# A change to a kernel

A Trainium2 kernel in Tile. Each change is traced through the code before it is run; then its result is given, and at the end why.

## The reference

~~~python
import numpy as np
import jax
import jax.numpy as jnp
def _softmax(x, axis=-1):
    return jax.nn.softmax(x, axis=axis)
def _gelu(x):
    return jax.nn.gelu(x, approximate=True)
def _silu(x):
    return jax.nn.silu(x)
def _sigmoid(x):
    return jax.nn.sigmoid(x)
def _layernorm(x, axis=-1, eps=1e-05):
    m = jnp.mean(x, axis=axis, keepdims=True)
    v = jnp.var(x, axis=axis, keepdims=True)
    return (x - m) / jnp.sqrt(v + eps)
def _scatter_add(tgt, idx, src, axis=0):
    return tgt.at[idx].add(src)
def _segment_sum(src, seg, n):
    return jax.ops.segment_sum(src, seg, n)
kernel_name = 'mk_gnn_ffn_d1_gnn_r8_3a3d5f'
def setup_inputs(seed: int=0):
    np.random.seed(seed)
    _w = jnp.asarray
    def _rec_inputs():
        import jax
        import jax.numpy as jnp
        _gk = jax.random.key(seed)
        x = -0.0003713 + 1 * jax.random.normal(jax.random.fold_in(_gk, 1), (6250, 256), jnp.float32)
        _s = jax.random.randint(jax.random.fold_in(_gk, 2), (50000,), 0, 6250, jnp.int32)
        _d = jax.random.randint(jax.random.fold_in(_gk, 3), (50000,), 0, 6250, jnp.int32)
        _loop = jnp.arange(6250, dtype=jnp.int32)
        src = jnp.concatenate([_s, _d, _loop])
        dst = jnp.concatenate([_d, _s, _loop])
        _o = jnp.argsort(dst, stable=True)
        src = src[_o]
        dst = dst[_o]
        return (x, src, dst)
    x, src, dst = _rec_inputs()
    def _L0_gnn_setup():
        import jax, jax.numpy as jnp
        import numpy as np
        N_NODES = 6250
        N_EDGES = 200000
        IN_FEATS = 256
        N_HIDDEN = 256
        key = jax.random.key(seed)
        k1, k2, k3, k4 = jax.random.split(key, 4)
        features = jax.random.normal(k1, (N_NODES, IN_FEATS), dtype=jnp.float32)
        edge_src = jax.random.randint(k2, (N_EDGES,), 0, N_NODES, dtype=jnp.int32)
        edge_dst = jax.random.randint(k3, (N_EDGES,), 0, N_NODES, dtype=jnp.int32)
        W = jax.random.normal(k4, (IN_FEATS, N_HIDDEN), dtype=jnp.float32) * (1.0 / np.sqrt(IN_FEATS))
        b = jnp.zeros((N_HIDDEN,), dtype=jnp.float32)
        return {'features': features, 'edge_src': edge_src, 'edge_dst': edge_dst, 'W': W, 'b': b}
    _L0_gnn_all = _L0_gnn_setup()
    _L0_gnn_in = {k: v for k, v in _L0_gnn_all.items() if k in ('W', 'b')}
    del _L0_gnn_all
    def _L0_ffn_setup():
        import jax, jax.numpy as jnp
        import numpy as np
        TOP_K = 2
        LN_EPS = 1e-05
        key = jax.random.key(seed)
        ks = jax.random.split(key, 8)
        B, S, D, E, H = (16, 1024, 256, 8, 1024)
        x = jax.random.normal(ks[0], (B, S, D), dtype=jnp.float32)
        Wr = jax.random.normal(ks[1], (D, E), dtype=jnp.float32) * 0.1
        br = jnp.zeros((E,), dtype=jnp.float32)
        ln_g = jnp.ones((E, D), dtype=jnp.float32)
        ln_b = jnp.zeros((E, D), dtype=jnp.float32)
        W1 = jax.random.normal(ks[2], (E, D, H), dtype=jnp.float32) * (1.0 / np.sqrt(D))
        b1 = jnp.zeros((E, H), dtype=jnp.float32)
        W2 = jax.random.normal(ks[3], (E, H, D), dtype=jnp.float32) * (1.0 / np.sqrt(H))
        b2 = jnp.zeros((E, D), dtype=jnp.float32)
        return {'x': x, 'Wr': Wr, 'br': br, 'ln_g': ln_g, 'ln_b': ln_b, 'W1': W1, 'b1': b1, 'W2': W2, 'b2': b2}
    _L0_ffn_all = _L0_ffn_setup()
    _L0_ffn_in = {k: v for k, v in _L0_ffn_all.items() if k in ('Wr', 'br', 'ln_g', 'ln_b', 'W1', 'b1', 'W2', 'b2')}
    del _L0_ffn_all
    return {'x': x, 'src': src, 'dst': dst, 'L0_gnn_W': _L0_gnn_in['W'], 'L0_gnn_b': _L0_gnn_in['b'], 'L0_ffn_Wr': _L0_ffn_in['Wr'], 'L0_ffn_br': _L0_ffn_in['br'], 'L0_ffn_ln_g': _L0_ffn_in['ln_g'], 'L0_ffn_ln_b': _L0_ffn_in['ln_b'], 'L0_ffn_W1': _L0_ffn_in['W1'], 'L0_ffn_b1': _L0_ffn_in['b1'], 'L0_ffn_W2': _L0_ffn_in['W2'], 'L0_ffn_b2': _L0_ffn_in['b2']}
def reference(x, src, dst, L0_gnn_W, L0_gnn_b, L0_ffn_Wr, L0_ffn_br, L0_ffn_ln_g, L0_ffn_ln_b, L0_ffn_W1, L0_ffn_b1, L0_ffn_W2, L0_ffn_b2):
    import jax
    import jax.numpy as jnp
    def _L0_gnn_ref(features, edge_src, edge_dst, W, b):
        import jax, jax.numpy as jnp
        import numpy as np
        N_NODES = 6250
        N_EDGES = 200000
        IN_FEATS = 256
        N_HIDDEN = 256
        ones = jnp.ones(edge_src.shape[0], dtype=features.dtype)
        out_deg = jax.ops.segment_sum(ones, edge_src, num_segments=N_NODES)
        in_deg = jax.ops.segment_sum(ones, edge_dst, num_segments=N_NODES)
        norm_src = jax.lax.rsqrt(jnp.maximum(out_deg, 1.0))
        norm_dst = jax.lax.rsqrt(jnp.maximum(in_deg, 1.0))
        xw = features @ W
        msg = xw[edge_src] * norm_src[edge_src][:, None]
        agg = jax.ops.segment_sum(msg, edge_dst, num_segments=N_NODES)
        h = agg * norm_dst[:, None] + b
        return jax.nn.relu(h)
    def _L0_ffn_ref(x, Wr, br, ln_g, ln_b, W1, b1, W2, b2):
        import jax, jax.numpy as jnp
        import numpy as np
        TOP_K = 2
        LN_EPS = 1e-05
        B, S, D = x.shape
        N = B * S
        xt = x.reshape(N, D)
        logits = xt @ Wr + br
        probs = jax.nn.softmax(logits, axis=-1)
        top_p, top_idx = jax.lax.top_k(probs, TOP_K)
        weights = top_p / top_p.sum(axis=-1, keepdims=True)
        mu = xt.mean(axis=-1, keepdims=True)
        var = ((xt - mu) ** 2).mean(axis=-1, keepdims=True)
        xn = (xt - mu) * jax.lax.rsqrt(var + LN_EPS)
        xe = xn[None, :, :] * ln_g[:, None, :] + ln_b[:, None, :]
        h = jax.nn.gelu(jnp.einsum('end,edh->enh', xe, W1) + b1[:, None, :], approximate=False)
        y = jnp.einsum('enh,ehd->end', h, W2) + b2[:, None, :]
        y_tok = jnp.transpose(y, (1, 0, 2))
        sel = jnp.take_along_axis(y_tok, top_idx[:, :, None], axis=1)
        out = (weights[:, :, None] * sel).sum(axis=1)
        return out.reshape(B, S, D)
    x = x + _L0_gnn_ref(_layernorm(x, axis=-1), src, dst, L0_gnn_W, L0_gnn_b)
    x = x + _L0_ffn_ref(_layernorm(x, axis=-1)[None], L0_ffn_Wr, L0_ffn_br, L0_ffn_ln_g, L0_ffn_ln_b, L0_ffn_W1, L0_ffn_b1, L0_ffn_W2, L0_ffn_b2)[0]
    return x
_drawn_inputs = setup_inputs
def setup_inputs(seed=0):
    import zlib
    import numpy as np
    out = dict(_drawn_inputs(seed))
    spreads = {'L0_gnn_b': (0.0, 0.1),
     'L0_ffn_br': (0.0, 0.1),
     'L0_ffn_ln_g': (1.0, 0.2),
     'L0_ffn_ln_b': (0.0, 0.1),
     'L0_ffn_b1': (0.0, 0.1),
     'L0_ffn_b2': (0.0, 0.1)}
    factors = {}
    for name, (base, spread) in spreads.items():
        noise = np.random.default_rng([zlib.crc32(name.encode()), seed]).standard_normal(out[name].shape)
        drawn = base * np.exp(spread * noise) if base else spread * noise
        out[name] = jnp.asarray(drawn.astype(out[name].dtype))
    for name, factor in factors.items():
        out[name] = (out[name] * factor).astype(out[name].dtype)
    return out
~~~

## The kernel

This version passes the check below. Parts that the changes do not touch are left out, as marked.

~~~python
from contextlib import ExitStack
import concourse.bass as bass
import concourse.tile as tile
from concourse import mybir
from concourse._compat import with_exitstack
from concourse.masks import make_identity
F32 = mybir.dt.float32
BF16 = mybir.dt.bfloat16
I32 = mybir.dt.int32
AF = mybir.ActivationFunctionType
ALU = mybir.AluOpType
AX = mybir.AxisListType
PSUM = bass.MemoryType.PSUM
DRAM = bass.MemoryType.DRAM
P = 128
EPS = 1e-5
@with_exitstack
def gnn_then_moe(
    ctx: ExitStack,
    tc: tile.TileContext,
    x: bass.AP,
    src: bass.AP,
    dst: bass.AP,
    gnn_w: bass.AP,
    gnn_b: bass.AP,
    wr: bass.AP,
    br: bass.AP,
    wcat: bass.AP,
    b2: bass.AP,
    out: bass.AP,
):
    nc = tc.nc
    N, D = x.shape
    NE = src.shape[0]
    E = wr.shape[1]
    KD = D // P
    WROW = wcat.shape[1]
    H = (WROW - 2 * KD) * P // (KD * P + D + 1)
    HC = H // P
    NT = -(-N // P)
    NPAD = NT * P
    LASTROWS = N - (NT - 1) * P
    GT = 7
    NG = NT // GT
    assert NT % GT == 0
# ... lines 46 to 56 stand in the diff
    GC = 32
    TB = 256
    SB = TB // P
    NB = (2 * N + E * (TB - 1)) // TB
    GS = (9, 8, 8, 8, 7, 5, 4)
    assert sum(GS) == NT
    GMAX = max(GS)
    STEPN = BE * N / NE
    STEPN = int(STEPN * 16) / 16
    SLACK = 48.0
    CLOSE = []
    for t in range(NT):
        CLOSE.append(min(NBE - 1, max(0, -int(-((t + 1) * P + SLACK) // STEPN) - 1)))
    CLOSE[NT - 1] = NBE - 1
    for t in range(NT):
        for b in range(CLOSE[t] + 1, NBE):
            assert STEPN * b - SLACK >= (t + 1) * P or t == NT - 1
    SURE = []
    for g in range(len(GS)):
        n = min(N, P * sum(GS[: g + 1]))
        SURE.append(max(0, (2 * n - E * (TB - 1)) // TB))
    SURE[-1] = NB
    STEPS = [k - (SURE[g - 1] if g else 0) for g, k in enumerate(SURE)]
    MMAX = max(STEPS)
    CAPR = -(-N // TB) * TB + TB
    BLANK = E * CAPR
    GONE = BLANK + TB
    NXS = GONE + 2 * P
    XW = D + 4
    OW2 = KD * H
    OB1 = OW2 + HC * D
    OG = OB1 + HC
    OB = OG + KD
    assert WROW == OB + KD
    dram = ctx.enter_context(tc.tile_pool(name="dram", bufs=1, space=DRAM))
    const = ctx.enter_context(tc.tile_pool(name="const", bufs=1))
    route = ctx.enter_context(tc.tile_pool(name="route", bufs=1))
    ytab = dram.tile([NPAD, NPC * D], BF16, name="ytab")
    stray = dram.tile([NPAD + P, D], F32, name="stray")
    xs = dram.tile([NXS, XW], F32, name="xs")
    wr_sb = const.tile([P, KD, E], F32, name="wr_sb")
    gw_sb = const.tile([P, KD, D], F32, name="gw_sb")
    gb_sb = const.tile([P, D], F32, name="gb_sb")
    br_sb = const.tile([P, E], F32, name="br_sb")
    b2_sb = const.tile([E, D], F32, name="b2_sb")
    split = LASTROWS // 32 * 32
    edges = ctx.enter_context(tc.tile_pool(name="edges", bufs=1))
    accpool = ctx.enter_context(tc.tile_pool(name="acc", bufs=1))
    hist_stack = ExitStack()
    hl = hist_stack.enter_context(tc.tile_pool(name="hl", bufs=1, side="right"))
    accT = accpool.tile([P, KD, NPAD], F32, name="accT")
    nd = route.tile([P, NT], F32, name="nd")
    deg_in = route.tile([P, NT], F32, name="deg_in")
    def inv_sqrt(pool, v, n, tag, bias=None):
        sd = pool.tile([P, n], F32, tag=tag + "_sd", name=tag + "_sd")
        if bias is None:
            nc.scalar.activation(sd, v, AF.Sqrt)
        else:
            nc.scalar.activation(sd, v, AF.Sqrt, bias=bias)
        rs = pool.tile([P, n], F32, tag=tag + "_rs", name=tag + "_rs")
        nc.vector.reciprocal(rs, sd)
        return rs
    def stats(pool, mv, v):
        st = pool.tile([P, 6], F32, tag="bnst", name="bnst")
        nc.vector.bn_stats(st, v)
        nc.vector.bn_aggr(mv, st)
# ... lines 123 to 132 stand in the diff
    relT = edges.tile([P, NCOL], BF16, name="relT")
    win_i = edges.tile([1, NBE], I32, name="win_i")
# ... lines 135 to 169 stand in the diff
        for g in range(NG):
            t0, t1 = g * GT, min((g + 1) * GT, NT - 1)
            nc.sync.dma_start(
                xres[:, t0:t1, :],
                x[t0 * P : t1 * P, :].rearrange("(t p) d -> p t d", p=P),
            )
        for r0, r1 in ((0, split), (split, LASTROWS)):
# ... lines 177 to 222 stand in the diff
        order = const.tile([P, E], F32, name="order")
        nc.gpsimd.iota(order, pattern=[[-1, E]], base=E, channel_multiplier=0,
                       allow_small_or_imprecise_dtypes=True)
        first_row = const.tile([P, E], F32, name="first_row")
        nc.gpsimd.iota(first_row, pattern=[[CAPR, E]], base=0, channel_multiplier=0,
                       allow_small_or_imprecise_dtypes=True)
# ... lines 229 to 358 stand in the diff
            name="slp", bufs=1, space=PSUM
        ) as slp:
            before = sl.tile([P, P], F32, name="before")
            nc.gpsimd.memset(before, 1.0)
            nc.gpsimd.affine_select(
                out=before, in_=before, compare_op=ALU.is_gt, fill=0.0, base=0,
                pattern=[[-1, P]], channel_multiplier=1,
            )
            dump = sl.tile([P, 1], F32, name="dump")
            nc.vector.tensor_scalar(dump, pcol, float(NPAD), None, op0=ALU.add)
            flats = stray.rearrange("(p r) c -> p (r c)", p=P)
            width = (NPAD + P) // P * D
            for c0 in range(0, width, 6400):
# ... lines 372 to 389 stand in the diff
                dcol = sl.tile([P, 1], F32, name="dcol")
                nc.vector.tensor_copy(dcol, mine[:, bass.ds(c, 1)])
                raw = sl.tile([P, NPC * D], BF16, name="raw")
                nc.gpsimd.indirect_dma_start(
                    out=raw, out_offset=None, in_=ytab,
                    in_offset=bass.IndirectOffsetOnAxis(ap=scol, axis=0),
                )
                whole = sl.tile([P, D], F32, name="whole")
                nc.vector.tensor_tensor(whole, raw[:, :D], raw[:, D : 2 * D], ALU.add)
                nc.vector.tensor_tensor(whole, whole, raw[:, 2 * D :], ALU.add)
                dT = slp.tile([P, P], F32, name="dT")
                nc.tensor.transpose(dT, dcol.to_broadcast([P, P]), ident)
                same = sl.tile([P, P], F32, name="same")
                nc.vector.scalar_tensor_tensor(
                    same, dT, dcol, ones, op0=ALU.is_equal, op1=ALU.mult
                )
                earlier = sl.tile([P, P], F32, name="earlier")
                dup = sl.tile([P, 1], F32, name="dup")
                nc.vector.scalar_tensor_tensor(
                    earlier, dT, dcol, before, op0=ALU.is_equal, op1=ALU.mult,
                    accum_out=dup,
                )
                first = sl.tile([P, 1], F32, name="first")
                nc.vector.tensor_scalar(first, dup, 0.0, None, op0=ALU.is_equal)
                keep = sl.tile([P, 1], F32, name="keep")
                nc.vector.scalar_tensor_tensor(
                    keep, dcol, 0.0, first, op0=ALU.is_ge, op1=ALU.mult
                )
                to = sl.tile([P, 1], F32, name="to")
                nc.vector.tensor_tensor(to, dcol, dump, ALU.subtract)
                nc.vector.tensor_tensor(to, to, keep, ALU.mult)
                to_i = sl.tile([P, 1], I32, name="to_i")
                nc.vector.tensor_tensor(to_i, to, dump, ALU.add)
                ps = slp.tile([P, D], F32, name="ps")
                nc.tensor.matmul(ps, same, whole, start=True, stop=True)
                sums = sl.tile([P, D], F32, name="sums")
                nc.scalar.copy(sums, ps)
                nc.gpsimd.indirect_dma_start(
                    out=stray,
                    out_offset=bass.IndirectOffsetOnAxis(ap=to_i, axis=0),
                    in_=sums, in_offset=None, compute_op=ALU.add,
                )
            for t in range(NT):
                back = sl.tile([P, D], F32, tag="back", name="back")
                nc.sync.dma_start(back, stray[t * P : (t + 1) * P, :])
                for k in range(KD):
                    ptb = slp.tile([P, P], F32, tag="ptb", name="ptb")
                    nc.tensor.transpose(ptb, back[:, k * P : (k + 1) * P], ident)
                    nc.vector.tensor_copy(accT[:, k, t * P : (t + 1) * P], ptb)
    early_stack.close()
    def ordered(engine, ap, top, before):
        loads, (v,) = nc.values_load_multi_w_load_instructions(
            ap, engines=(engine,), min_val=0, max_val=top,
            skip_runtime_bounds_check_because="made from counts that stay in range",
            bass_reorder=False,
        )
        if before is not None:
            for ins in loads:
                tc.add_manual_dep(
                    ins.ins, before.ins.name,
# ... lines 450 to 455 left out
    msgp = ctx.enter_context(tc.tile_pool(name="msg", bufs=3 * CE))
    selp = ctx.enter_context(tc.tile_pool(name="sel", bufs=3))
    mps = ctx.enter_context(tc.tile_pool(name="mps", bufs=2, space=PSUM))
    s3 = ctx.enter_context(tc.tile_pool(name="s3", bufs=2))
    sa = ctx.enter_context(tc.tile_pool(name="sa", bufs=1, space=PSUM))
    r = ctx.enter_context(tc.tile_pool(name="r", bufs=1))
# ... lines 462 to 469 left out
    def tile_sums(t, i, n, x2, mv1):
        x_t = s3.tile([P, D], F32, tag="x_t", name="x_t")
        if t < NT - 1:
            nc.sync.dma_start(x_t, x[t * P : (t + 1) * P, :])
        else:
            nc.vector.memset(x_t, 0.0)
            for r0, r1 in ((0, split), (split, LASTROWS)):
                nc.sync.dma_start(x_t[r0:r1, :], x[t * P + r0 : t * P + r1, :])
        pw = psum("pa")[:, :D]
        for k in range(KD):
            nc.tensor.matmul(
                pw, accT[:, k, t * P : (t + 1) * P], gw_sb[:, k, :],
                start=(k == 0), stop=(k == KD - 1),
            )
        h = s3.tile([P, D], F32, tag="h", name="h")
        nc.vector.scalar_tensor_tensor(
            h, pw, nd[:, t : t + 1], gb_sb, op0=ALU.mult, op1=ALU.add
# ... lines 487 to 490 left out
        stats(s3, mv1[:, i, :], x2[:, i, :])
    def running(bufs, first, n):
        a, d, i = first, 1, 0
        while d < n:
            b = bufs[i % 2]
# ... lines 496 to 499 left out
    def route_group(g, t0, n, x2, mv1):
        last_group = g == len(GS) - 1
        has_last = t0 + n == NT
        rs1 = inv_sqrt(s3, mv1[:, :n, 1], n, "l1", eps)
        rowt = s3.tile([P, GMAX, XW], F32, tag="rowt", name="rowt")
        mv2 = s3.tile([P, GMAX, 2], F32, tag="mv2", name="mv2")
        logits = r.tile([P, n, E], F32, tag="logits", name="logits")
        for i in range(n):
            nc.vector.tensor_scalar(
                rowt[:, i, :D], x2[:, i, :], mv1[:, i, 0:1], rs1[:, i : i + 1],
                op0=ALU.subtract, op1=ALU.mult,
            )
            stats(s3, mv2[:, i, :], rowt[:, i, :D])
            pt = psum("pb").rearrange("p (k q) -> p k q", q=P)
            for k in range(KD):
                nc.tensor.transpose(pt[:, k, :], rowt[:, i, k * P : (k + 1) * P], ident)
            xtT = s3.tile([P, KD, P], F32, tag="xtT", name="xtT")
# ... lines 517 to 528 left out
        for i in range(n):
            nc.scalar.activation(
                rowt[:, i, :D], rowt[:, i, :D], AF.Identity,
                bias=shift[:, i : i + 1], scale=rs2[:, i : i + 1],
# ... lines 533 to 589 left out
        base = small("base", E)
# ... lines 591 to 639 left out
        if m:
# ... lines 641 to 652 left out
            upto = running([small(f"upto{i}", E) for i in range(2)], ready, E)
# ... lines 654 to 694 left out
            nc.vector.tensor_scalar(
                some, some, -float(P), float(E * P), op0=ALU.mult, op1=ALU.add
            )
            wrow_i = s3.tile([1, MMAX], I32, tag="wrow_i", name="wrow_i")
# ... lines 699 to 702 left out
        nc.vector.tensor_tensor(
            wfull, hot[:, :n, :], rowt[:, :n, D + 1 : D + 2].to_broadcast([P, n, E]), ALU.mult
        )
        nc.vector.tensor_tensor(
            w2nd, hot[:, n:, :], rowt[:, :n, D + 2 : D + 3].to_broadcast([P, n, E]), ALU.mult
        )
        nc.vector.tensor_tensor(wfull, wfull, w2nd, ALU.add)
        for i in range(n):
            t = t0 + i
            pt = psum("pb")[:E, :P]
            nc.tensor.transpose(pt, wfull[:, i, :], ident)
            wT = s3.tile([E, P], F32, tag="wT", name="wT")
            nc.scalar.copy(wT, pt)
            pb = psum("pa")[:, :D]
            nc.tensor.matmul(pb, wT, b2_sb, start=True, stop=True)
            keep = s3.tile([P, D], F32, tag="keep", name="keep")
            nc.vector.tensor_tensor(keep, pb, x2[:, i, :], ALU.add)
            if t < NT - 1:
                parts = ((0, P),)
            else:
                parts = ((0, split), (split, LASTROWS))
            for r0, r1 in parts:
                d = nc.sync.dma_start(out[t * P + r0 : t * P + r1, :], keep[r0:r1, :])
                for o in adds:
                    tc.declare_no_dep(d.ins, o.ins, reason="rows of other tokens")
                bases.append(d)
        return steps
    def expert_step(steps, i):
        m, code, row_i, wrow_i = steps
        w = wgt.tile([P, WROW], F32, tag="w", name="w")
        wv = ordered(
            mybir.EngineType.SP, wrow_i[0:1, i : i + 1], (E - 1) * P, state["w_prev"]
        )
        state["w_prev"] = nc.sync.dma_start(w, wcat[bass.ds(wv, P), :])
        xin = fin.tile([P, SB, XW], F32, tag="xin", name="xin")
        rv = ordered(
            mybir.EngineType.SP, row_i[0:1, i : i + 1], BLANK, state["w_prev"]
# ... lines 740 to 745 left out
        to = fin.tile([P, SB], F32, tag="to", name="to")
        nc.vector.scalar_tensor_tensor(
            to, xin[:, :, D], 0.0, dump_out, op0=ALU.is_equal, op1=ALU.mult
        )
        to_i = fin.tile([P, SB], I32, tag="to_i", name="to_i")
        nc.vector.scalar_tensor_tensor(
            to_i, xin[:, :, D], -1.0, to, op0=ALU.add, op1=ALU.add
        )
        gate = fin.tile([P, SB], F32, tag="gate", name="gate")
        is1 = fin.tile([P, SB], F32, tag="is1", name="is1")
        nc.vector.tensor_tensor(gate, xin[:, :, D + 1], xin[:, :, D + 2], ALU.subtract)
        nc.vector.scalar_tensor_tensor(
            is1, xin[:, :, D + 3], code[:, i : i + 1], gate, op0=ALU.is_equal, op1=ALU.mult
        )
        nc.vector.tensor_tensor(gate, is1, xin[:, :, D + 2], ALU.add)
        pt = ftp.tile([P, KD, TB], F32, tag="ptf", name="ptf")
        for k in range(KD):
            for s in range(SB):
                nc.tensor.transpose(
                    pt[:, k, s * P : (s + 1) * P], xin[:, s, k * P : (k + 1) * P], ident
                )
        xeT = fw.tile([P, KD, TB], F32, tag="xeT", name="xeT")
        for k in range(KD):
            nc.vector.tensor_scalar(
                xeT[:, k, :], pt[:, k, :], w[:, OG + k : OG + k + 1],
                w[:, OB + k : OB + k + 1], op0=ALU.mult, op1=ALU.add,
            )
        hT = fh.tile([P, HC, TB], F32, tag="hT", name="hT")
        for c in range(HC):
# ... lines 775 to 778 left out
            for k in range(KD):
                nc.tensor.matmul(
                    ph[:, c % 2, :], w[:, k * H + c * P : k * H + (c + 1) * P],
                    xeT[:, k, :], start=(k == 0), stop=(k == KD - 1),
                )
            nc.scalar.activation(
                hT[:, c, :], ph[:, c % 2, :], AF.Gelu, bias=w[:, OB1 + c : OB1 + c + 1]
            )
        py = fyp.tile([P, SB, D], F32, tag="py", name="py")
        yo = fin.tile([P, SB, D], F32, tag="yo", name="yo")
        pair = []
        for s in range(SB):
# ... lines 791 to 797 left out
            nc.vector.tensor_scalar(
                yo[:, s, :], py[:, s, :], gate[:, s : s + 1], None, op0=ALU.mult
            )
        for s in range(SB):
            ad = nc.gpsimd.indirect_dma_start(
                out=out, out_offset=bass.IndirectOffsetOnAxis(ap=to_i[:, s : s + 1], axis=0),
                in_=yo[:, s, :], in_offset=None, compute_op=ALU.add,
            )
            for o in pair:
                tc.declare_no_dep(ad.ins, o.ins, reason="a token is once in a block")
            pair.append(ad)
            adds.append(ad)
        yield
    def all_steps(steps):
        m = steps[0]
        runs = [expert_step(steps, i) for i in range(m)]
        next(runs[0])
        for i in range(m):
            if i + 1 < m:
                next(runs[i + 1])
            for _ in runs[i]:
                yield
# ... lines 820 to 825 stand in the diff
    tiles_done = 0
    group, in_group, t_base = 0, 0, 0
    x2 = mv1 = None
    work = None
    HISTB = len(starts) * 2 // 3
    ready_at = []
    for g in range(len(GS)):
        ready_at.append(max(CLOSE[sum(GS[: g + 1]) - 1], HISTB))
    left = 0
    for b in range(NBE):
        msgs = []
        for j in range(CE):
            c = b * CE + j
            msg = msgp.tile([P, NPC * D], BF16, tag="msg", name="msg")
            nc.gpsimd.indirect_dma_start(
                out=msg, out_offset=None, in_=ytab,
                in_offset=bass.IndirectOffsetOnAxis(ap=srcT[:, c : c + 1], axis=0),
            )
            msgs.append(msg)
        oh = selp.tile([P, CE, WIN], BF16, tag="oh", name="oh")
        nc.vector.tensor_tensor(
            oh, iota_w,
            relT[:, b * CE : (b + 1) * CE, None].to_broadcast([P, CE, WIN]),
            ALU.is_equal,
        )
        pm = mps.tile([P, KD, WIN], F32, tag="pm", name="pm")
        for k in range(KD):
            for j in range(CE):
                for q in range(NPC):
                    nc.tensor.matmul(
                        pm[:, k, :], msgs[j][:, q * D + k * P : q * D + (k + 1) * P],
                        oh[:, j, :], start=(j == 0 and q == 0),
                        stop=(j == CE - 1 and q == NPC - 1),
                    )
        w = ordered(mybir.EngineType.DVE, win_i[0:1, b : b + 1], NPAD - WIN, added)
        added = nc.vector.tensor_tensor(
            accT[:, :, bass.ds(w, WIN)], accT[:, :, bass.ds(w, WIN)], pm, ALU.add
        )
        if done < len(starts):
            upto = min(len(starts), (b + 1) * len(starts) // HISTB)
            for c0 in starts[done:upto]:
                count(cnt_pool, hist_d, "dst", c0)
            done = upto
            if done == len(starts):
                nc.vector.tensor_scalar(deg_in, hist_d, 1.0, None, op0=ALU.max)
                nc.scalar.activation(deg_in, deg_in, AF.Sqrt)
                nc.vector.reciprocal(nd, deg_in)
                hist_stack.close()
                wgt = ffn_stack.enter_context(tc.tile_pool(name="wgt", bufs=2))
                fin = ffn_stack.enter_context(tc.tile_pool(name="fin", bufs=2))
                fw = ffn_stack.enter_context(tc.tile_pool(name="fw", bufs=2))
                fh = ffn_stack.enter_context(tc.tile_pool(name="fh", bufs=1))
                ftp = ffn_stack.enter_context(tc.tile_pool(name="ftp", bufs=1, space=PSUM))
                fhp = ffn_stack.enter_context(tc.tile_pool(name="fhp", bufs=2, space=PSUM))
                fyp = ffn_stack.enter_context(tc.tile_pool(name="fyp", bufs=1, space=PSUM))
        if work is not None:
            blocks = max(1, ready_at[group] - b)
            for _ in range(-(-left // blocks)):
# ... lines 884 to 886 left out
        if done == len(starts):
            while tiles_done < NT and CLOSE[tiles_done] <= b:
# ... lines 889 to 895 left out
                if in_group == GS[group]:
                    if work is not None:
                        for _ in work:
# ... lines 899 to 907 left out
    assert tiles_done == NT
    if work is not None:
        for _ in work:
            pass
    ffn_stack.close()
# ... lines 913 to 915 left out
def kernel(**inputs):
# ... lines 917 to 921 left out
    E, D, H = w1.shape
# ... lines 923 to 932 left out
    feeds = {
        "x": inp["x"],
        "src": inp["src"],
        "dst": inp["dst"],
        "gnn_w": inp["L0_gnn_W"],
        "gnn_b": inp["L0_gnn_b"],
        "wr": inp["L0_ffn_Wr"],
        "br": inp["L0_ffn_br"],
        "wcat": wcat,
        "b2": inp["L0_ffn_b2"],
# ... lines 943 to 957 left out
~~~

## The check

Each version is built for the chip and then run in the instruction-level simulator with its race detector on. The run must end, and the outputs must be finite and agree with the reference within bounds. A version can fail by a data race, a semaphore race, a deadlock, NaN or inf, wrong values, a read of memory that it has not written, or a refusal by the build. The simulator fills memory that was never written with NaN and refuses most reads of bytes that still belong to an earlier tile. Tile gives a tile its slot at its first write; tiles of one tag take their slots in the order in which the code first writes them, while other ready work may be reordered; a deadlock over slots is found when the kernel is built.

## Change 1, to the kernel above

~~~diff
--- before.py
+++ after.py
@@ -46,11 +46,12 @@
     FULL = NE // P
     REST = NE - FULL * P
     NCH = FULL + (1 if REST else 0)
-    CE = 6
+    CE = 7
     BE = CE * P
     NBE = -(-NE // BE)
     LASTE = NE - (NBE - 1) * BE
     NCOL = NBE * CE
+    assert NBE <= P
     WIN = 64
     NPC = 3
     NOWHERE = -1000000
@@ -123,10 +124,10 @@
     early_stack = ExitStack()
     early = early_stack.enter_context(tc.tile_pool(name="early", bufs=1))
     xres = early.tile([P, NT, D], F32, name="xres")
-    NR = (P, NBE - P)
-    dst_f = [early.tile([n, BE], F32, name=f"dst_f{h}") for h, n in enumerate(NR)]
-    bad = [early.tile([n, BE], F32, name=f"bad{h}") for h, n in enumerate(NR)]
+    dst_f = early.tile([NBE, BE], F32, name="dst_f")
+    inside = early.tile([NBE, BE], F32, name="inside")
     flag_i = early.tile([1, 1], I32, name="flag_i")
+    flat = {n: hl.tile([P, NCH], I32, name=f"{n}_flat") for n in ("src", "dst")}
     lo = {n: hl.tile([P, NCH], BF16, name=f"{n}_lo") for n in ("src", "dst")}
     hi = {n: hl.tile([P, NCH], BF16, name=f"{n}_hi") for n in ("src", "dst")}
     srcT = edges.tile([P, NCOL], I32, name="srcT")
@@ -135,35 +136,67 @@
     iota_lo = hl.tile([P, P, GC], BF16, name="iota_lo")
     iota_hi = hl.tile([P, NT, GC], BF16, name="iota_hi")
     iota_w = edges.tile([P, CE, WIN], BF16, name="iota_w")
-    scale = early.tile([P, NT], F32, name="scale")
-    mv = early.tile([P, NT, 2], F32, name="mv")
-    with tc.tile_pool(name="rows", bufs=1) as rows, tc.tile_pool(
+    accf = accT.rearrange("p k n -> p (k n)")
+    def digits(pool, name, pin):
+        for op, by, to in (
+            (ALU.bitwise_and, P - 1, lo), (ALU.logical_shift_right, 7, hi)
+        ):
+            part = pool.tile([P, NCH], I32, tag="part", name="part")
+            ins = nc.vector.tensor_scalar(part, flat[name], by, None, op0=op)
+            if pin:
+                tc.keep_in_program_order(ins)
+            nc.vector.tensor_copy(to[name], part)
+    def count(pool, hist, name, c0):
+        n = min(GC, NCH - c0)
+        oh_hi = pool.tile([P, NT, GC], BF16, tag="oh_hi", name="oh_hi")
+        nc.vector.tensor_tensor(
+            oh_hi[:, :, :n], iota_hi[:, :, :n],
+            hi[name][:, None, c0 : c0 + n].to_broadcast([P, NT, n]), ALU.is_equal,
+        )
+        oh_lo = pool.tile([P, P, GC], BF16, tag="oh_lo", name="oh_lo")
+        nc.vector.tensor_tensor(
+            oh_lo[:, :, :n], iota_lo[:, :, :n],
+            lo[name][:, None, c0 : c0 + n].to_broadcast([P, P, n]), ALU.is_equal,
+        )
+        for c in range(n):
+            nc.tensor.matmul(
+                hist, oh_lo[:, :, c], oh_hi[:, :, c],
+                start=(c0 + c == 0), stop=(c0 + c == NCH - 1),
+            )
+    starts = list(range(0, NCH, GC))
+    with tc.manual_schedule(
+        engines={mybir.EngineType.DVE, mybir.EngineType.Activation}
+    ), tc.tile_pool(
+        name="rows", bufs=1
+    ) as rows, tc.tile_pool(
         name="rowsp", bufs=2, space=PSUM
-    ) as rowsp:
-        flat = {}
-        rows_i = {}
-        for name, v, pad in (("src", src, 0), ("dst", dst, NOWHERE)):
-            f = rows.tile([P, NCH], I32, name=f"{name}_flat")
-            nc.vector.memset(f[:, FULL:NCH], NPAD - 1)
-            b = rows.tile([NR[1], BE], I32, name=f"{name}_b")
-            nc.vector.memset(b, pad)
-            a = rows.tile([P, BE], I32, name=f"{name}_a")
-            flat[name] = f
-            rows_i[name] = (a, b)
-        for name, v in (("src", src), ("dst", dst)):
-            f, (a, b) = flat[name], rows_i[name]
+    ) as rowsp, tc.tile_pool(
+        name="s1h", bufs=1, space=PSUM
+    ) as s1h:
+        s1_stack = ExitStack()
+        s1o = s1_stack.enter_context(tc.tile_pool(name="s1o", bufs=2, side="right"))
+        in_rows = {n: rows.tile([NBE, BE], I32, name=f"{n}_rows") for n in ("src", "dst")}
+        zeros = const.tile([P, SB * XW], F32, name="zeros")
+        nc.vector.memset(flat["src"][:, FULL:NCH], NPAD - 1)
+        low = NBE // 32 * 32
+        nc.vector.memset(in_rows["src"][low:, :], 0)
+        nc.vector.memset(in_rows["dst"][low:, :], NOWHERE)
+        nc.vector.memset(zeros, 0.0)
+        def load_flat(name, v):
+            f = flat[name]
             nc.sync.dma_start(f[:, :FULL], v[: FULL * P].rearrange("(p c) -> p c", p=P))
             if REST:
                 nc.sync.dma_start(
                     f[:REST, FULL:NCH], v[FULL * P :].rearrange("(p c) -> p c", c=1)
                 )
-            nc.scalar.dma_start(a, v[: P * BE].rearrange("(p c) -> p c", p=P))
+        load_flat("src", src)
+        for name, v in (("src", src), ("dst", dst)):
             nc.scalar.dma_start(
-                b[: NR[1] - 1, :],
-                v[P * BE : (NBE - 1) * BE].rearrange("(p c) -> p c", c=BE),
+                in_rows[name][: NBE - 1, :],
+                v[: (NBE - 1) * BE].rearrange("(p c) -> p c", c=BE),
             )
             nc.scalar.dma_start(
-                b[NR[1] - 1 : NR[1], :LASTE],
+                in_rows[name][NBE - 1 : NBE, :LASTE],
                 v[(NBE - 1) * BE :].rearrange("(p c) -> p c", p=1),
             )
         nc.vector.memset(xres[:, NT - 1, :], 0.0)
@@ -177,46 +210,37 @@
             nc.sync.dma_start(
                 xres[r0:r1, NT - 1, :], x[(NT - 1) * P + r0 : (NT - 1) * P + r1, :]
             )
-        nc.scalar.dma_start(gw_sb, gnn_w.rearrange("(k p) d -> p k d", p=P))
-        nc.scalar.dma_start(wr_sb, wr.rearrange("(k p) e -> p k e", p=P))
-        nc.scalar.dma_start(b2_sb, b2)
-        nc.scalar.dma_start(
+        nc.vector.memset(flat["dst"][:, FULL:NCH], NPAD - 1)
+        load_flat("dst", dst)
+        nc.sync.dma_start(gw_sb, gnn_w.rearrange("(k p) d -> p k d", p=P))
+        nc.sync.dma_start(wr_sb, wr.rearrange("(k p) e -> p k e", p=P))
+        nc.sync.dma_start(b2_sb, b2)
+        nc.sync.dma_start(
             gb_sb, bass.AP(tensor=gnn_b.tensor, offset=gnn_b.offset, ap=[[0, P], [1, D]])
         )
-        nc.scalar.dma_start(
+        nc.sync.dma_start(
             br_sb, bass.AP(tensor=br.tensor, offset=br.offset, ap=[[0, P], [1, E]])
         )
-        ident = const.tile([P, P], F32, name="ident")
-        make_identity(nc, ident)
         nc.gpsimd.iota(iota_hi, pattern=[[1, NT], [0, GC]], base=0, channel_multiplier=0,
                        allow_small_or_imprecise_dtypes=True)
         nc.gpsimd.iota(iota_lo, pattern=[[1, P], [0, GC]], base=0, channel_multiplier=0,
                        allow_small_or_imprecise_dtypes=True)
-        nc.gpsimd.memset(accT, 0.0)
+        pcol = const.tile([P, 1], F32, name="pcol")
+        nc.gpsimd.iota(pcol, pattern=[[0, 1]], base=0, channel_multiplier=1,
+                       allow_small_or_imprecise_dtypes=True)
+        ident = const.tile([P, P], F32, name="ident")
+        make_identity(nc, ident)
+        s_f = rows.tile([NBE, BE], F32, name="s_f")
+        nc.gpsimd.tensor_copy(s_f, in_rows["src"])
+        nc.gpsimd.tensor_copy(dst_f, in_rows["dst"])
         nc.gpsimd.iota(iota_w, pattern=[[0, CE], [1, WIN]], base=0, channel_multiplier=0,
                        allow_small_or_imprecise_dtypes=True)
-        ones = const.tile([P, P], F32, name="ones")
-        nc.vector.memset(ones, 1.0)
         after = const.tile([P, P], F32, name="after")
         nc.gpsimd.memset(after, 1.0)
         nc.gpsimd.affine_select(
             out=after, in_=after, compare_op=ALU.is_gt, fill=0.0, base=0,
             pattern=[[1, P]], channel_multiplier=-1,
         )
-        pcol = const.tile([P, 1], F32, name="pcol")
-        nc.gpsimd.iota(pcol, pattern=[[0, 1]], base=0, channel_multiplier=1,
-                       allow_small_or_imprecise_dtypes=True)
-        eps = const.tile([P, 1], F32, name="eps")
-        nc.vector.memset(eps, EPS)
-        dump_xs = const.tile([P, 2], F32, name="dump_xs")
-        dump_out = const.tile([P, 2], F32, name="dump_out")
-        for s in range(2):
-            nc.vector.tensor_scalar(
-                dump_xs[:, s : s + 1], pcol, float(GONE + s * P), None, op0=ALU.add
-            )
-            nc.vector.tensor_scalar(
-                dump_out[:, s : s + 1], pcol, float(N + 1 + s * P), None, op0=ALU.add
-            )
         tok1 = const.tile([P, NT], F32, name="tok1")
         nc.gpsimd.iota(tok1, pattern=[[P, NT]], base=1, channel_multiplier=1,
                        allow_small_or_imprecise_dtypes=True)
@@ -229,130 +253,149 @@
         step_no = const.tile([P, MMAX], F32, name="step_no")
         nc.gpsimd.iota(step_no, pattern=[[1, MMAX]], base=0, channel_multiplier=0,
                        allow_small_or_imprecise_dtypes=True)
-        zeros = const.tile([P, SB * XW], F32, name="zeros")
-        nc.vector.memset(zeros, 0.0)
-        valid = const.tile([P, 1], F32, name="valid")
-        nc.vector.tensor_scalar(valid, pcol, float(LASTROWS), None, op0=ALU.is_lt)
-        accf = accT.rearrange("p k n -> p (k n)")
+        HEAD = 3072
+        for c0 in range(0, HEAD, 1024):
+            nc.vector.memset(accf[:, c0 : c0 + 1024], 0.0)
+        for c0 in range(HEAD, KD * NPAD, 2048):
+            n = min(2048, KD * NPAD - c0)
+            nc.scalar.copy(accf[:, c0 : c0 + n], zeros[:, 0:1].to_broadcast([P, n]))
+        ones = const.tile([P, P], F32, name="ones")
+        nc.vector.memset(ones, 1.0)
+        eps = const.tile([P, 1], F32, name="eps")
+        nc.vector.memset(eps, EPS)
+        digits(rows, "src", False)
         nc.sync.dma_start(
             xs[BLANK : BLANK + TB, :].rearrange("(p s) d -> p (s d)", p=P), zeros
         )
-        for name in ("src", "dst"):
-            part_i = rows.tile([P, NCH], I32, tag="part_i", name="part_i")
-            nc.vector.tensor_scalar(part_i, flat[name], P - 1, None, op0=ALU.bitwise_and)
-            nc.vector.tensor_copy(lo[name], part_i)
-            part_j = rows.tile([P, NCH], I32, tag="part_i", name="part_j")
-            nc.vector.tensor_scalar(
-                part_j, flat[name], 7, None, op0=ALU.logical_shift_right
-            )
-            nc.vector.tensor_copy(hi[name], part_j)
-        strays = rows.tile([P, 2, 2], F32, name="strays")
-        nc.vector.memset(strays, 0.0)
-        wrow = rowsp.tile([1, 2, P], F32, tag="wrow", name="wrow")
-        for h in range(2):
-            n = NR[h]
-            s_f = rows.tile([n, BE], F32, tag="s_f", name="s_f")
-            nc.gpsimd.tensor_copy(s_f, rows_i["src"][h])
-            nc.gpsimd.tensor_copy(dst_f[h], rows_i["dst"][h])
-            w_f = rows.tile([n, 1], F32, tag="w_f", name="w_f")
-            nc.vector.tensor_scalar(
-                w_f, dst_f[h][:, 0:1], float(NPAD - WIN), None, op0=ALU.min
-            )
-            rel = rows.tile([n, BE], F32, tag="rel", name="rel")
-            nc.vector.tensor_scalar(rel, dst_f[h], w_f, None, op0=ALU.subtract)
-            early_b = rows.tile([n, 1], F32, tag="early_b", name="early_b")
-            nc.vector.tensor_scalar(
-                early_b, pcol[:n], STEPN, STEPN * h * P - SLACK, op0=ALU.mult, op1=ALU.add
-            )
-            real = rows.tile([n, BE], F32, tag="real", name="real")
-            nc.vector.tensor_scalar(
-                real, dst_f[h], early_b, -100000.0, op0=ALU.is_lt, op1=ALU.mult
-            )
-            nc.vector.tensor_tensor(rel, rel, real, ALU.add)
-            nc.vector.tensor_scalar(real, dst_f[h], 0.0, None, op0=ALU.is_ge)
-            nc.vector.scalar_tensor_tensor(
-                bad[h], rel, 0.0, real, op0=ALU.is_lt, op1=ALU.mult,
-                accum_out=strays[:n, h, 0:1],
-            )
-            nc.vector.scalar_tensor_tensor(
-                real, rel, float(WIN), real, op0=ALU.is_ge, op1=ALU.mult,
-                accum_out=strays[:n, h, 1:2],
-            )
-            nc.vector.tensor_tensor(bad[h], bad[h], real, ALU.add)
-            nc.tensor.transpose(wrow[:, h, :n], w_f, ident[:n, :n])
-            nc.vector.tensor_copy(win_i[:, h * P : h * P + n], wrow[:, h, :n])
-            b0 = h * P
-            for v, vT in ((s_f, srcT), (rel, relT)):
-                vT3 = vT.rearrange("p (b j) -> p j b", j=CE)
-                for j0 in range(0, CE, 3):
-                    pt = rowsp.tile([P, 3, P], F32, tag="ptE", name="ptE")
-                    for j in range(j0, j0 + 3):
-                        nc.tensor.transpose(
-                            pt[:, j - j0, :n], v[:, j * P : (j + 1) * P], ident[:n, :n]
+        sums = rows.tile([P, NT], F32, name="sums")
+        mean_n = rows.tile([P, NT], F32, name="mean_n")
+        sqs = rows.tile([P, NT], F32, name="sqs")
+        shift0 = rows.tile([P, NT], F32, name="shift0")
+        junk = rows.tile([P, D], F32, name="junk")
+        hist = s1h.tile([P, NT], F32, name="hist")
+        chunks = iter(starts)
+        def counts(n):
+            for c0, _ in zip(chunks, range(n)):
+                count(s1o, hist, "src", c0)
+        counts(2)
+        for t in range(NT):
+            nc.scalar.activation(junk, xres[:, t, :], AF.Identity,
+                                 accum_out=sums[:, t : t + 1])
+        counts(9)
+        nc.vector.tensor_scalar(mean_n, sums, -1.0 / D, None, op0=ALU.mult)
+        for t in range(NT):
+            nc.scalar.activation(junk, xres[:, t, :], AF.Square, bias=mean_n[:, t : t + 1],
+                                 accum_out=sqs[:, t : t + 1])
+        nc.scalar.activation(sqs, sqs, AF.Sqrt, bias=eps, scale=1.0 / D)
+        srcP = srcT.rearrange("p (b j) -> p j b", j=CE)
+        relP = relT.rearrange("p (b j) -> p j b", j=CE)
+        def turn(v, to):
+            for j0 in range(0, CE, 4):
+                m = min(4, CE - j0)
+                pt = rowsp.tile([P, 4, P], F32, tag="ptE", name="ptE")
+                for j in range(j0, j0 + m):
+                    nc.tensor.transpose(
+                        pt[:, j - j0, :NBE], v[:, j * P : (j + 1) * P], ident[:NBE, :NBE]
+                    )
+                nc.scalar.copy(to[:, j0 : j0 + m, :], pt[:, :m, :NBE])
+        turn(s_f, srcP)
+        w_f = rows.tile([NBE, 1], F32, name="w_f")
+        nc.vector.tensor_scalar(
+            w_f, dst_f[:, 0:1], float(NPAD - WIN), None, op0=ALU.min
+        )
+        late = rows.tile([NBE, 1], F32, name="late")
+        nc.vector.tensor_scalar(
+            late, pcol[:NBE], STEPN, -SLACK, op0=ALU.mult, op1=ALU.add
+        )
+        rel = rows.tile([NBE, BE], F32, name="rel")
+        nc.vector.tensor_scalar(
+            rel, dst_f, late, -100000.0, op0=ALU.is_lt, op1=ALU.mult
+        )
+        nc.vector.scalar_tensor_tensor(
+            rel, rel, w_f, dst_f, op0=ALU.subtract, op1=ALU.add
+        )
+        turn(rel, relP)
+        counts(9)
+        rs0 = rows.tile([P, NT], F32, name="rs0")
+        nc.vector.reciprocal(rs0, sqs)
+        nc.vector.tensor_tensor(shift0, mean_n, rs0, ALU.mult)
+        for t in range(NT):
+            nc.scalar.activation(xres[:, t, :], xres[:, t, :], AF.Identity,
+                                 bias=shift0[:, t : t + 1], scale=rs0[:, t : t + 1])
+        counts(len(starts))
+        deg = rows.tile([P, NT], F32, name="deg")
+        nc.vector.tensor_scalar(deg, hist, 1.0, None, op0=ALU.max)
+        nsd = rows.tile([P, NT], F32, name="nsd")
+        nc.scalar.activation(nsd, deg, AF.Sqrt)
+        wrow = rowsp.tile([1, P], F32, tag="wrow", name="wrow")
+        nc.tensor.transpose(wrow[:, :NBE], w_f, ident[:NBE, :NBE])
+        nc.vector.tensor_copy(win_i, wrow[:, :NBE])
+        ns = rows.tile([P, NT], F32, name="ns")
+        nc.vector.reciprocal(ns, nsd)
+        within = rows.tile([NBE, 1], F32, name="within")
+        dump_xs = const.tile([P, 2], F32, name="dump_xs")
+        dump_out = const.tile([P, 2], F32, name="dump_out")
+        valid = const.tile([P, 1], F32, name="valid")
+        flag_f = rows.tile([1, 1], F32, name="flag_f")
+        total = rowsp.tile([P, 1], F32, tag="total", name="total")
+        def the_rest(g):
+            if g == 0:
+                nc.vector.tensor_scalar(
+                    inside, rel, 0.0, float(WIN - 1), op0=ALU.max, op1=ALU.min
+                )
+            elif g == 1:
+                nc.vector.scalar_tensor_tensor(
+                    inside, inside, 0.0, rel, op0=ALU.add, op1=ALU.is_equal,
+                    accum_out=within,
+                )
+                nc.tensor.matmul(total, ones[:NBE, :], within, start=True, stop=True)
+            elif g == 3:
+                nc.vector.tensor_scalar(
+                    flag_f, total[0:1, :], -1.0, float(NE), op0=ALU.mult, op1=ALU.add
+                )
+                nc.vector.tensor_copy(flag_i, flag_f)
+            elif g == 2:
+                for s in range(2):
+                    nc.vector.tensor_scalar(
+                        dump_xs[:, s : s + 1], pcol, float(GONE + s * P), None, op0=ALU.add
+                    )
+                    nc.vector.tensor_scalar(
+                        dump_out[:, s : s + 1], pcol, float(N + 1 + s * P), None, op0=ALU.add
+                    )
+                nc.vector.tensor_scalar(valid, pcol, float(LASTROWS), None, op0=ALU.is_lt)
+        s1_stack.close()
+        with tc.tile_pool(name="s1y", bufs=2, side="right") as s1y:
+            ys_, ybs = {}, {}
+            for g in range(NG + 1):
+                if g < NG:
+                    y = ys_[g] = s1y.tile([P, GT, D], F32, tag="y", name="y")
+                    yb = ybs[g] = s1y.tile([P, GT, NPC * D], BF16, tag="yb", name="yb")
+                    for i in range(GT):
+                        t = g * GT + i
+                        nc.scalar.activation(yb[:, i, :D], xres[:, t, :], AF.Copy,
+                                             scale=ns[:, t : t + 1])
+                    for i in range(GT):
+                        t = g * GT + i
+                        nc.vector.scalar_tensor_tensor(
+                            y[:, i, :], xres[:, t, :], ns[:, t : t + 1], yb[:, i, :D],
+                            op0=ALU.mult, op1=ALU.subtract,
                         )
-                    nc.vector.tensor_copy(
-                        vT3[:, j0 : j0 + 3, b0 : b0 + n], pt[:, :, :n]
+                    if g % 2 == 0:
+                        nc.scalar.copy(yb[:, :, D : 2 * D], y)
+                    else:
+                        nc.vector.tensor_copy(yb[:, :, D : 2 * D], y)
+                    the_rest(g)
+                if g:
+                    y, yb = ys_[g - 1], ybs[g - 1]
+                    nc.vector.tensor_tensor(
+                        yb[:, :, 2 * D :], y, yb[:, :, D : 2 * D], ALU.subtract
                     )
-        total = rowsp.tile([P, 4], F32, tag="total", name="total")
-        nc.tensor.matmul(
-            total, ones, strays.rearrange("p a b -> p (a b)"), start=True, stop=True
-        )
-        flag_f = rows.tile([P, 1], F32, name="flag_f")
-        nc.vector.tensor_reduce(flag_f, total, AX.X, ALU.add)
-        nc.vector.tensor_copy(flag_i, flag_f[0:1, :])
-    def count(pool, hist, name, c0):
-        n = min(GC, NCH - c0)
-        oh_lo = pool.tile([P, P, GC], BF16, tag="oh_lo", name="oh_lo")
-        nc.vector.tensor_tensor(
-            oh_lo[:, :, :n], iota_lo[:, :, :n],
-            lo[name][:, None, c0 : c0 + n].to_broadcast([P, P, n]), ALU.is_equal,
-        )
-        oh_hi = pool.tile([P, NT, GC], BF16, tag="oh_hi", name="oh_hi")
-        nc.vector.tensor_tensor(
-            oh_hi[:, :, :n], iota_hi[:, :, :n],
-            hi[name][:, None, c0 : c0 + n].to_broadcast([P, NT, n]), ALU.is_equal,
-        )
-        for c in range(n):
-            nc.tensor.matmul(
-                hist, oh_lo[:, :, c], oh_hi[:, :, c],
-                start=(c0 + c == 0), stop=(c0 + c == NCH - 1),
-            )
-    starts = list(range(0, NCH, GC))
-    with tc.tile_pool(name="s1o", bufs=2) as s1o, tc.tile_pool(
-        name="s1h", bufs=1, space=PSUM
-    ) as s1h:
-        hist = s1h.tile([P, NT], F32, name="hist")
-        done = 0
-        for g in range(NG):
-            upto = (g + 1) * len(starts) // NG
-            for c0 in starts[done:upto]:
-                count(s1o, hist, "src", c0)
-            done = upto
-            for t in range(g * GT, (g + 1) * GT):
-                stats(s1o, mv[:, t, :], xres[:, t, :])
-        rs0 = inv_sqrt(s1o, mv[:, :, 1], NT, "ln", eps)
-        deg = s1o.tile([P, NT], F32, tag="deg", name="deg")
-        nc.vector.tensor_scalar(deg, hist, 1.0, None, op0=ALU.max)
-        ns = inv_sqrt(s1o, deg, NT, "ns")
-        nc.vector.tensor_tensor(scale, rs0, ns, ALU.mult)
-    with tc.tile_pool(name="s1y", bufs=2) as s1y:
-        for g in range(NG):
-            y = s1y.tile([P, GT, D], F32, tag="y", name="y")
-            yb = s1y.tile([P, GT, NPC * D], BF16, tag="yb", name="yb")
-            for i in range(GT):
-                t = g * GT + i
-                nc.vector.tensor_scalar(
-                    y[:, i, :], xres[:, t, :], mv[:, t, 0:1], scale[:, t : t + 1],
-                    op0=ALU.subtract, op1=ALU.mult,
-                )
-            nc.scalar.copy(yb[:, :, :D], y)
-            nc.vector.tensor_tensor(y, y, yb[:, :, :D], ALU.subtract)
-            nc.scalar.copy(yb[:, :, D : 2 * D], y)
-            nc.vector.tensor_tensor(yb[:, :, 2 * D :], y, yb[:, :, D : 2 * D], ALU.subtract)
-            nc.sync.dma_start(
-                ytab[g * GT * P : (g + 1) * GT * P, :].rearrange("(t p) d -> p t d", p=P),
-                yb,
-            )
+                    nc.sync.dma_start(
+                        ytab[(g - 1) * GT * P : g * GT * P, :].rearrange(
+                            "(t p) d -> p t d", p=P
+                        ),
+                        yb,
+                    )
     n_stray = nc.values_load(flag_i[0:1, 0:1], min_val=0, max_val=NCOL * P)
     with tc.If(n_stray > 0):
         with tc.tile_pool(name="sl", bufs=1) as sl, tc.tile_pool(
@@ -372,18 +415,21 @@
                 nc.sync.dma_start(flats[:, c0 : c0 + 6400], accf[:, :6400])
             mine = sl.tile([P, NCOL], F32, name="mine")
             m3 = mine.rearrange("p (b j) -> p b j", j=CE)
-            for h in range(2):
-                n = NR[h]
-                nc.vector.scalar_tensor_tensor(
-                    dst_f[h], dst_f[h], 1.0, bad[h], op0=ALU.add, op1=ALU.mult
-                )
-                nc.vector.tensor_scalar(dst_f[h], dst_f[h], -1.0, None, op0=ALU.add)
-                for j in range(CE):
-                    ptm = slp.tile([P, P], F32, tag="ptm", name="ptm")
-                    nc.tensor.transpose(
-                        ptm[:, :n], dst_f[h][:, j * P : (j + 1) * P], ident[:n, :n]
-                    )
-                    nc.vector.tensor_copy(m3[:, h * P : h * P + n, j], ptm[:, :n])
+            nc.vector.tensor_scalar(
+                inside, inside, -1.0, 1.0, op0=ALU.mult, op1=ALU.add
+            )
+            nc.vector.scalar_tensor_tensor(
+                dst_f, dst_f, 1.0, inside, op0=ALU.add, op1=ALU.mult
+            )
+            nc.vector.tensor_scalar(
+                dst_f, dst_f, -1.0, -1.0, op0=ALU.add, op1=ALU.max
+            )
+            for j in range(CE):
+                ptm = slp.tile([P, P], F32, tag="ptm", name="ptm")
+                nc.tensor.transpose(
+                    ptm[:, :NBE], dst_f[:, j * P : (j + 1) * P], ident[:NBE, :NBE]
+                )
+                nc.vector.tensor_copy(m3[:, :, j], ptm[:, :NBE])
             with tc.For_i(0, NCOL, 1) as c:
                 scol = sl.tile([P, 1], I32, name="scol")
                 nc.vector.tensor_copy(scol, srcT[:, bass.ds(c, 1)])
@@ -820,6 +866,7 @@
     cnt_pool = hist_stack.enter_context(tc.tile_pool(name="cnt", bufs=2, side="right"))
     dhp = hist_stack.enter_context(tc.tile_pool(name="dh", bufs=1, space=PSUM))
     hist_d = dhp.tile([P, NT], F32, name="hist_d")
+    digits(cnt_pool, "dst", True)
     ffn_stack = ExitStack()
     added = None
     done = 0
~~~

### Trace

1. Hunks in order.
- Constants: `CE` goes from 6 to 7, which changes `BE`, `NBE`, `LASTE`, `NCOL`, `STEPN` and `CLOSE`.
- Buffers: `dst_f` and `bad` halves become whole `dst_f` and `inside`; `flat` moves to pool `hl`.
- Helpers: `digits` is new, `count` and `starts` move up; a `manual_schedule` covers DVE and Activation.
- Loads: `in_rows` replaces the a/b halves, and the DMA queues change.
- Constants on chip: `accT` is zeroed by DVE and ScalarE; the iotas are reordered.
- Stage 1: ScalarE sums replace `bn_stats`. Source counting is now `counts(n)` over an iterator, into PSUM `hist`.
- Windows: `turn` uses tag `ptE`; `the_rest` makes `flag_i`; `yb` is split between engines.
- Stray path: uses `inside`. Tail: `digits(cnt_pool, "dst", True)`.

2. Constants. NE = 50000 + 50000 + 6250 = 106250. BE = 896, NBE = 119, LASTE = 106250 - 118*896 = 522, NCOL = 833, FULL = 830, REST = 10, NCH = 831. `assert NBE <= P` holds. STEPN = 896*6250/106250 = 52.705, cut to 52.6875. CLOSE takes a ceiling minus one, so its assert holds for every b above it. A block spans about 53 nodes against WIN = 64, and anything outside goes to the stray path.

3. Are all bytes of `in_rows` written? `low` = 96, so rows 96 to 118 get the pad, then DMAs fill rows 0 to 117 and columns 0 to 521 of row 118. Row 118's tail keeps 0 for source and -1000000 for destination. `flat` column 830 is memset to 6271 and its first 10 rows are loaded. Every byte has a writer.

4. Is the window arithmetic right? `rel` = (dst < late) * -100000, then `rel - w_f + dst`. A real edge at offset 20 stays 20; the pads are far below zero. Clamping to 0..63 and comparing with `rel` gives 1 only inside, so NE minus the sum is the stray count. The old test counted the outside edges instead. The pads enter neither count.

5. PSUM. `ptE` is [128, 4, 128] FP32, 2048 bytes, one bank. Three tags with two buffers in `rowsp` take 6 banks and `hist` one, 7 of 8. `turn` makes j0 = 0 with m = 4, then j0 = 4 with m = 3, all within CE = 7. The ScalarE copy reads only the written `pt[:, :m, :NBE]`. The `srcP` integers are below 6250, exact in FP32. The Trainium skill's PSUM page lets ScalarE read any dtype there, so this closes.

6. Can in-order DVE and ScalarE lock? `zeros` and `eps` are written by DVE before ScalarE needs them. `sums` by ScalarE precedes `mean_n` on DVE, which precedes the Square loop, then `sqs`, then `rs0`, then the normalization on ScalarE. The two `oh_lo` and `oh_hi` slots are freed by matmuls whose inputs precede them. `the_rest(1)` makes `total` before `the_rest(3)` reads it. No backward edge appears in the text.

7. Does `counts` reach every chunk? The lines are `chunks = iter(starts)` and `for c0, _ in zip(chunks, range(n)): count(s1o, hist, "src", c0)`. `starts` has 26 entries: 0, 32, up to 800. `zip` pulls its first argument first.
- `counts(2)`: takes entries 0 and 1. On the third trip it pulls entry 2 (c0 = 64) from `chunks`, then `range(2)` is exhausted and the loop ends. Entry 2 has been consumed and never counted.
- `counts(9)`: takes entries 3 to 11, then pulls and loses entry 12 (c0 = 384).
- the second `counts(9)`: takes entries 13 to 21 and loses entry 22 (c0 = 704).
- `counts(len(starts))`: takes entries 23, 24 and 25; here `chunks` ends first, so nothing more is lost.

8. Does anything recover the three chunks? `hist` starts with c0 + c = 0 in entry 0 and stops at 830 in entry 25. The accumulation group therefore opens and closes properly, and nothing hangs or stays unwritten. No other line adds the source degrees. The loss is 3 * 32 * 128 = 12288 edges of 106250, about 11.6 percent.

9. What does the loss do? `flat["src"]` holds edge p*830 + c, so the lost columns are scattered over the destination-sorted list and touch most sources. A degree near 17 reads about 15. `nsd` is its square root and `ns` the reciprocal, so `ns` is about 6 percent too large, with variation per node. Each row of `ytab` is scaled by `ns`, and every message carries it. With aggregates of spread about 0.24, the error in `x2` is about 0.015. The second layer norm and the top-2 choice then use `x2`; tokens near a tie change expert. The clamp `ALU.max` with 1.0 keeps all this finite.

10. Other accesses. The destination count still walks `starts[done:upto]` by slices and loses nothing. `digits` for "dst" reads `flat["dst"]`, still held by `hl` until `hist_stack.close()`. `accf` is covered: 0 to 3072 by DVE, then pieces of 2048 to 12544 by ScalarE. Pad rows of `xres` are zero, their variance zero, and `eps` keeps the reciprocal finite.

11. Space. `msg` grows by 3 * 1536 = 4608 bytes; `flat` and `part` put about 13 KiB on the right side. By the printed tiles that side holds about 54 KB, near the expert pools that follow it. Lines left out hold some tiles, so the total cannot be formed.

12. Weighing. The dropped chunks follow from Python's trace on every schedule. The build's space and the scheduling helper are only possible risks. The forecast is a run that ends finite with out-degrees too small: a six percent scale error, far above the precision that the three-way BF16 split of `ytab` serves, plus changed expert choices.

Verdict before the run: it gives wrong values (chance of passing: 4 in 100).

### Result

The version gave wrong values.

~~~text
output 0 (6250, 256): relative error 3.694e-02 (under 2e-2 is asked for); farthest at (2051, 109): -0.4319725036621094 for 1.5555025339126587
~~~

## Trying a fix

Step 7 found this fault: `zip(chunks, range(n))` pulls from `chunks` before `range(n)` ends, so entries at c0 = 64, 384 and 704 are never counted. Too small source degrees scale `ytab` wrongly, which fits relative error 3.694e-02 and the far value at (2051, 109).

~~~diff
--- before.py
+++ after.py
@@ -276,5 +276,5 @@
         chunks = iter(starts)
         def counts(n):
-            for c0, _ in zip(chunks, range(n)):
+            for _, c0 in zip(range(n), chunks):
                 count(s1o, hist, "src", c0)
         counts(2)
~~~

With `range(n)` first, an exhausted range ends the loop before `chunks` is advanced. The calls then take 2, 9, 9 and the last 6 of 26 entries, so `hist` gets all 831 columns and still opens at 0 and stops at 830. Three more chunks use the same two slots per tag, in order, so space is unchanged. The remaining risk is a second numeric fault hidden by the first, which the traced window and split arithmetic does not suggest. Chance of passing: 92 in 100.

The patched version passed the check.

The pass confirms that the three lost chunks were what put the output outside its bound, and shows no second fault; it was not run on a chip. It does not show how much of the error came from changed expert choices. The patch cures the fault and gives up nothing of the change: the staged `counts` calls remain. The destination count takes slices and needs no mending.

## Why change 1 failed

The deciding rule is Python's: `zip` asks its arguments in order, so an item taken from the first is discarded when the second is found empty. With a shared iterator first, every call that its range ends costs one item. Before the change, `for c0 in starts[done:upto]` with `done = upto` handed over by index, where nothing can be lost. The missing matmuls are absent from the program, so a chip would compute the same wrong degrees (not run).

The trace in hindsight. The forecast was right, by the true cause, and step 7 decided it. Recounted: 831 columns in chunks of 32 give 26 entries; 3 * 32 * 128 = 12288, 11.6 percent; 1/sqrt(0.884) is about 1.06. Step 9's error size in `x2` and its changed experts are estimates, consistent with the result but not separately shown.

Step 6 inspected only some DVE and ScalarE pairs, and step 11 formed no total; the run reaching an output comparison settles both for this simulator. The patched version differs from the failing one only in the `zip` line, so its pass shows no fault in the window arithmetic, the stray count or the new pools on the inputs of the check.

To carry over. When a loop is split into calls that share one iterator, run the hand-over between calls by hand: `zip` with the shared iterator first discards one item each time the other argument ends it.
